# A change to a kernel

A Trainium2 kernel in Tile for eight cores. Each change is traced through the code before it is run; then its result is given, and at the end why.

## The inputs

From the reference program:

~~~python
kernel_name = 'mk_adaln_d1_jaxref_r8_a389e4'
~~~

The reference program's inputs, by name, type and shape, before any split over the cores:

~~~text
L0_attn_x: bfloat16 [16, 512, 128]
L0_attn_wq: bfloat16 [128, 128]
L0_attn_bq: bfloat16 [128]
L0_attn_wk: bfloat16 [128, 128]
L0_attn_bk: bfloat16 [128]
L0_attn_wv: bfloat16 [128, 128]
L0_attn_bv: bfloat16 [128]
L0_attn_wo: bfloat16 [128, 128]
L0_attn_bo: bfloat16 [128]
L0_ffn_gate_w: bfloat16 [8, 128]
L0_ffn_w1: bfloat16 [8, 128, 128]
L0_ffn_w2: bfloat16 [8, 128, 128]
L0_ffn_w3: bfloat16 [8, 128, 128]
L0_ffn_w1s: bfloat16 [1, 128, 128]
L0_ffn_w2s: bfloat16 [1, 128, 128]
L0_ffn_w3s: bfloat16 [1, 128, 128]
L0_c: bfloat16 [16, 128]
L0_wmod: bfloat16 [128, 768]
~~~

## The kernel

This version passes the check below.

~~~python
from contextlib import ExitStack
from concourse import bass_isa, mybir
import concourse.bass as bass
import concourse.tile as tile
from concourse.libnrt import ArmIdentity
from concourse.replica_groups import get_dma_mask_from_physical
F32 = mybir.dt.float32
BF16 = mybir.dt.bfloat16
ACTF = mybir.ActivationFunctionType
ALU = mybir.AluOpType
AX = mybir.AxisListType
ET = mybir.EngineType
PSUM = bass.MemoryType.PSUM
NB = 2
S = 512
D = 128
H = 16
NW = 8
PAD = 32
NE = 8
BIG = -1.0e30
L_HI, L_LO = 1.0e28, 1.0e-30
SHIFT = 40.0
EPS = 1e-5
SCALE = 8 ** -0.5
NC = 8
ARMS = 256
def _chip(k):
    a = ArmIdentity(k, n=ARMS)
    return [m for m in range(ARMS) if m // 128 == k // 128 and ArmIdentity(m, n=ARMS).pa.rid == a.pa.rid]
_ROUTES = {}
def _route(k, rank):
    if (k, rank) not in _ROUTES:
        src = ArmIdentity(k, n=ARMS).pa
        to = next(a.pa for a in (ArmIdentity(m, n=ARMS) for m in _chip(k)) if a.logical % NC == rank)
        _ROUTES[k, rank] = to, (get_dma_mask_from_physical(src.phys, to.phys) if src.phys != to.phys else 0)
    return _ROUTES[k, rank]
def input_shard_spec():
    c8 = ("core_a", "core_b", "hbm")
    return {"L0_attn_x": (c8, None, None), "L0_c": (c8, None)}
def kernel(tc, ins, outs):
    with ExitStack() as ctx:
        _body(ctx, tc, tc.nc, ins, outs[0])
def _body(ctx, tc, nc, ins, out):
    ent = ctx.enter_context
    cst = ent(tc.tile_pool(name="cst", bufs=1))
    wk = ent(tc.tile_pool(name="wk", bufs=2))
    sp = ent(tc.tile_pool(name="sp", bufs=2, space=PSUM))
    mp = ent(tc.tile_pool(name="mp", bufs=3, space=PSUM))
    pp = ent(tc.tile_pool(name="pp", bufs=1, space=PSUM))
    V, A, T, G = nc.vector, nc.scalar, nc.tensor, nc.gpsimd
    def ct(name, shape, dt=BF16):
        return cst.tile(shape, dt, name=name)
    x = ins["L0_attn_x"]
    xl0 = ct("xl0", [128, 4, D])
    xt = [ct(f"xt{b}", [128, 4, D]) for b in range(NB)]
    cc_ = ct("cc", [128, 2])
    cols = ct("cols", [128, 4])
    gwT = ct("gwT", [128, 8])
    wmod = ct("wmod", [128, 768])
    wsq = ct("wsq", [128, 4, 128])
    w1 = ct("w1", [128, NE + 1, 128])
    w2 = ct("w2", [128, NE + 1, 128])
    w3 = ct("w3", [128, NE + 1, 128])
    ident = ct("ident", [128, 128])
    sel = ct("sel", [128, 64])
    amask = ct("amask", [128, 3, 128])
    bmask = ct("bmask", [128, 8, 64])
    hmask = ct("hmask", [128, 8], F32)
    hmaskw = ct("hmaskw", [128, 8, 64])
    ones1 = ct("ones1", [1, 128])
    onesq = ct("onesq", [128, 128])
    zer = ct("zer", [128, 512])
    epst = ct("epst", [128, 1], F32)
    colf = ct("colf", [128, 4], F32)
    mod = ct("mod", [128, 6, 2], F32)
    gsc = ct("gsc", [128, 2, 2], F32)
    wT = ct("wT", [128, 4, 128])
    sc = ct("sc", [128, 2], F32)
    schi = ct("schi", [128, 2])
    sclo = ct("sclo", [128, 2])
    woG = [ct(f"woG{b}", [128, 128]) for b in range(NB)]
    w2G = [ct(f"w2G{b}", [128, NE + 1, 128]) for b in range(NB)]
    gbr = ct("gbr", [128, 2, 128])
    brow = [ct(f"brow{b}", [1, 128]) for b in range(NB)]
    hT = [ct(f"hT{b}", [128, S + 2 * PAD]) for b in range(NB)]
    kT = [ct(f"kT{b}", [128, S + 2 * PAD]) for b in range(NB)]
    q = [ct(f"q{b}", [128, S]) for b in range(NB)]
    qx = [ct(f"qx{b}", [128, NW, 8, 64]) for b in range(NB)]
    vt = [ct(f"vt{b}", [128, NW, 8, 18]) for b in range(NB)]
    onz = [ct(f"onz{i}", [128, 2, 8, 16]) for i in range(2)]
    rla = ct("rla", [128, NB, NW, 8], F32)
    oT = [ct(f"oT{b}", [128, S]) for b in range(NB)]
    y = [ct(f"y{b}", [128, 4, 128], F32) for b in range(NB)]
    h2T = [ct(f"h2T{b}", [128, 4, 128]) for b in range(NB)]
    gg = [ct(f"gg{b}", [128, 4, NE]) for b in range(NB)]
    gT = [ct(f"gT{b}", [NE, 512]) for b in range(NB)]
    gbs = [ct(f"gbs{b}", [128, NE + 1, 512]) for b in range(NB)]
    xg = [ct(f"xg{b}", [128, NE + 1, 512]) for b in range(NB)]
    ob = [ct(f"ob{b}", [128, 4, 128]) for b in range(NB)]
    xh = {k: ct(f"xh{k}", [128, 4, 128]) for k in ("a0", "a1", "m0", "m1")}
    st = {k: ct(f"st{k}", [128, 4, 6], F32) for k in xh}
    mv = {k: ct(f"mv{k}", [128, 4, 2], F32) for k in xh}
    rs = {k: ct(f"rs{k}", [128, 4], F32) for k in xh}
    nm = {k: ct(f"nm{k}", [128, 4], F32) for k in xh}
    def dma(o, i):
        nc.sync.dma_start(out=o, in_=i)
    def loads():
        xa = x[0].rearrange("(j p) d -> p j d", p=128)
        dma(xl0[:, 0:2], xa[:, 0:2])
        dma(cc_[:], ins["L0_c"].rearrange("b d -> d b"))
        dma(wmod[:, 0:256], ins["L0_wmod"][:, 0:256])
        dma(xl0[:, 2:4], xa[:, 2:4])
        dma(wsq[:, 0, :], ins["L0_attn_wq"][:, :])
        dma(wsq[:, 1, :], ins["L0_attn_wk"][:, :])
        dma(cols[:, 0:1], ins["L0_attn_bq"].rearrange("(d o) -> d o", o=1))
        dma(cols[:, 1:2], ins["L0_attn_bk"].rearrange("(d o) -> d o", o=1))
        dma(wsq[:, 2, :], ins["L0_attn_wv"][:, :])
        dma(xt[1][:], x[1].rearrange("(p j) d -> p j d", j=4))
        dma(wmod[:, 256:768], ins["L0_wmod"][:, 256:768])
        dma(wsq[:, 3, :], ins["L0_attn_wo"][:, :])
        dma(cols[:, 2:3], ins["L0_attn_bv"].rearrange("(d o) -> d o", o=1))
        dma(cols[:, 3:4], ins["L0_attn_bo"].rearrange("(d o) -> d o", o=1))
        dma(xt[0][:], x[0].rearrange("(p j) d -> p j d", j=4))
        dma(gwT[:], ins["L0_ffn_gate_w"].rearrange("e d -> d e"))
        for t, n in ((w1, "w1"), (w3, "w3"), (w2, "w2")):
            dma(t[:, 0, :], ins["L0_ffn_" + n + "s"][0])
            dma(t[:, 1:9, :], ins["L0_ffn_" + n].rearrange("e d h -> d e h"))
    def consts1():
        V.memset(zer[:], 0.0)
        V.memset(epst[:], EPS)
        G.memset(ident[:], 0.0)
        G.affine_select(out=ident[:], in_=ident[:], pattern=[[-1, 128]], compare_op=ALU.not_equal,
                        fill=1.0, base=0, channel_multiplier=1)
        V.memset(ones1[:], 1.0)
        V.memset(onesq[:], 1.0)
        V.memset(amask[:, 1, :], SHIFT / SCALE / -BIG)
        V.tensor_tensor(sel[:], ident[:, 0:64], ident[:, 64:128], ALU.add)
        V.tensor_scalar(bmask[:], sel[:].unsqueeze(1).to_broadcast([128, 8, 64]), BIG, None, ALU.mult)
        for hb in (0, 64):
            am = amask[hb:hb + 64, 1, :]
            G.affine_select(out=am, in_=am, pattern=[[1, 128]], compare_op=ALU.is_ge,
                            fill=1.0, base=0, channel_multiplier=-1)
            G.affine_select(out=am, in_=am, pattern=[[-1, 128]], compare_op=ALU.is_ge,
                            fill=1.0, base=64, channel_multiplier=1)
        for t in (hT[0], kT[0]):
            G.memset(t[:, 0:PAD], 0.0)
            G.memset(t[:, PAD + S:], 0.0)
        G.tensor_copy(amask[:, 0, :], amask[:, 1, :])
        G.memset(amask[:, 0, 0:32], 1.0)
        G.tensor_copy(amask[:, 2, :], amask[:, 1, :])
        G.memset(amask[:, 2, 96:128], 1.0)
        for b in range(NB):
            G.memset(vt[b][:, :, :, 16:17], 1.0)
        for t in onz:
            G.memset(t[:], 0.0)
        for t in (hT[1], kT[1]):
            G.memset(t[:, 0:PAD], 0.0)
            G.memset(t[:, PAD + S:], 0.0)
    def consts2():
        V.tensor_reduce(hmask[:], sel[:].rearrange("p (j d) -> p j d", d=8), AX.X, ALU.add)
        V.tensor_copy(hmaskw[:], hmask[:].unsqueeze(2).to_broadcast([128, 8, 64]))
    def bn(k, src, js):
        for j in js:
            V.bn_stats(st[k][:, j, :], src[:, j, :])
    def aggr(k, js):
        for j in js:
            V.bn_aggr(mv[k][:, j, :], st[k][:, j, :])
    def rstd(k, js):
        sl = slice(js[0], js[-1] + 1)
        A.activation(rs[k][:, sl], mv[k][:, sl, 1], ACTF.Ln, bias=epst[:])
        A.activation(rs[k][:, sl], rs[k][:, sl], ACTF.Exp, scale=-0.5)
    nwt = {}
    def newton(k):
        if k not in nwt:
            nwt[k] = [ct(f"{n}{k}", [128, 4], F32) for n in ("nu", "num", "ny", "nt")]
        u, um, yy, t = nwt[k]
        I32 = mybir.dt.int32
        out = [
            lambda: V.tensor_scalar(u[:], mv[k][:, :, 1], EPS, None, ALU.add),
            lambda: V.tensor_scalar(um[:], u[:], -0.5, None, ALU.mult),
            lambda: V.tensor_scalar(t[:].bitcast(I32), u[:].bitcast(I32), 1, None, ALU.logical_shift_right),
            lambda: V.tensor_scalar(yy[:].bitcast(I32), t[:].bitcast(I32), -1, 0x5f3759df, ALU.mult, ALU.add),
        ]
        for i in range(2):
            dst = rs[k] if i == 1 else yy
            out += [
                lambda: V.tensor_tensor(t[:], yy[:], yy[:], ALU.mult),
                lambda: V.tensor_tensor(t[:], t[:], um[:], ALU.mult),
                lambda dst=dst: V.scalar_tensor_tensor(dst[:], t[:], 1.5, yy[:], ALU.add, ALU.mult),
            ]
        return out
    def norm_v(k, src, js):
        for j in js:
            V.tensor_scalar(xh[k][:, j, :], src[:, j, :], mv[k][:, j, 0:1], rs[k][:, j:j + 1],
                            ALU.subtract, ALU.mult)
    def norm_g(k, src, js):
        sl = slice(js[0], js[-1] + 1)
        G.tensor_tensor(nm[k][:, sl], mv[k][:, sl, 0], rs[k][:, sl], ALU.mult)
        G.tensor_scalar(nm[k][:, sl], nm[k][:, sl], -1.0, None, ALU.mult)
        for j in js:
            G.tensor_scalar(xh[k][:, j, :], src[:, j, :], rs[k][:, j:j + 1], nm[k][:, j:j + 1],
                            ALU.mult, ALU.add)
    def xposes(k, js):
        ps = mp.tile([128, 4, 128], BF16, name="xhT", tag="m")
        for j in js:
            T.transpose(ps[:, j, :], xh[k][:, j, :], ident[:])
        return ps
    def silu_c1():
        A.activation(sc[:], cc_[:], ACTF.Exp, scale=-1.0)
        V.tensor_scalar(sc[:], sc[:], 1.0, None, ALU.add)
    def silu_c2():
        V.reciprocal(sc[:], sc[:])
    def silu_c3():
        V.tensor_tensor(schi[:], sc[:], cc_[:], ALU.mult)
    def silu_c4():
        V.tensor_tensor(sc[:], sc[:], cc_[:], ALU.mult)
    def silu_c5():
        V.tensor_tensor(sclo[:], sc[:], schi[:], ALU.subtract)
    mod2 = []
    def fill(n):
        f = mp.tile([128, 512], F32, name="fil", tag="m")
        for _ in range(n):
            T.matmul(f[:], lhsT=zer[:, 0:128], rhs=zer[:], start=True, stop=True)
    def mod_mm(blks, parts, pool, tag):
        ps = pool.tile([128, 6, 2], F32, name="mod_ps", tag=tag)
        for blk in blks:
            for k, s in enumerate(parts):
                T.matmul(ps[:, blk, :], lhsT=wmod[:, blk * 128:(blk + 1) * 128], rhs=s[:],
                         start=k == 0, stop=k == len(parts) - 1)
        return ps
    def qkv_half(h):
        cs = slice(PAD + 256 * h, PAD + 256 * h + 256)
        pq = mp.tile([128, 256], F32, name="pqh", tag="m")
        pk = mp.tile([128, 256], F32, name="pkh", tag="m")
        T.matmul(pk[:], lhsT=wT[:, 1, :], rhs=hT[0][:, cs], start=True, stop=True)
        T.matmul(pq[:], lhsT=wT[:, 0, :], rhs=hT[0][:, cs], start=True, stop=True)
        V.tensor_scalar(kT[0][:, cs], pk[:], colf[:, 1:2], None, ALU.add)
        A.activation(q[0][:, 256 * h:256 * h + 256], pq[:], ACTF.Identity, bias=colf[:, 0:1])
    def v_mm(b, w0, w1_):
        pv = mp.tile([128, 4, 8, 16], F32, name="pvp", tag="m")
        for w in range(w0, w1_):
            T.matmul(pv[:, w - w0], lhsT=hT[b][:, 64 * w:64 * w + 128], rhs=wT[:, 2, :], start=True, stop=True)
        return pv
    def qx_w(b, w, eng=V):
        eng.tensor_tensor(qx[b][:, w], q[b][:, 64 * w:64 * w + 64].unsqueeze(1).to_broadcast([128, 8, 64]),
                          hmaskw[:], ALU.mult)
    ptile, po_t = {}, {}
    def qk(g):
        b, w = divmod(g, NW)
        s = sp.tile([128, 2, 512], F32, name="s", tag="s")
        var = 0 if w == 0 else (2 if w == NW - 1 else 1)
        for gr in range(2):
            r = slice(64 * gr, 64 * gr + 64)
            T.matmul(s[:, gr, :], lhsT=kT[b][r, 64 * w:64 * w + 128], rhs=qx[b][r, w], start=True, stop=False)
        for gr in range(2):
            r = slice(64 * gr, 64 * gr + 64)
            T.matmul(s[:, gr, :], lhsT=amask[r, var, :], rhs=bmask[r], start=False, stop=True)
        return s
    def qk_exp(g):
        s = qk(g)
        p = wk.tile([128, 1024], BF16, name="p", tag="p", bufs=4)
        A.activation(p[:], s[:], ACTF.Exp, scale=SCALE)
        ptile[g] = p
    am8 = ct("am8", [128, NW, 128])
    rls = ct("rls", [128, NB, 8], F32)
    def slow_softmax(w, b):
        qf = qx[b][:].rearrange("p w h q -> p (w h q)")
        af = am8[:].rearrange("p w k -> p (w k)")
        vf = vt[b][:].rearrange("p w i c -> p (w i c)")
        cur = []
        for nm_, src, step, n in (("kw", kT[b][:], 64, 128), ("qw", qf, 512, 512), ("aw", af, 128, 128), ("vw", vf, 144, 144)):
            c = wk.tile([128, n], BF16, name="slow_" + nm_, tag="slow_" + nm_, bufs=1)
            V.tensor_copy(c[:], src[:, bass.ds(w * step, n)])
            cur.append(c)
        kw, qw, aw, vw = cur
        s = sp.tile([128, 2, 512], F32, name="s", tag="s")
        for gr in range(2):
            r = slice(64 * gr, 64 * gr + 64)
            T.matmul(s[:, gr, :], lhsT=kw[r], rhs=qw[r], start=True, stop=False)
        for gr in range(2):
            r = slice(64 * gr, 64 * gr + 64)
            T.matmul(s[:, gr, :], lhsT=aw[r], rhs=bmask[r], start=False, stop=True)
        sb = wk.tile([128, 1024], F32, name="slow_s", tag="slow_s", bufs=1)
        mx = wk.tile([128, 1024], F32, name="slow_m", tag="slow_m", bufs=1)
        p = wk.tile([128, 1024], BF16, name="slow_p", tag="slow_p", bufs=1)
        V.tensor_copy(sb[:], s[:].rearrange("p g n -> p (g n)"))
        G.partition_all_reduce(mx[:], sb[:], 128, bass_isa.ReduceOp.max)
        V.tensor_tensor(sb[:], sb[:], mx[:], ALU.subtract)
        A.activation(p[:], sb[:], ACTF.Exp, scale=SCALE)
        po = pp.tile([128, 8, 17], F32, name="po", tag="po")
        for i in range(8):
            T.matmul(po[:, i, :], lhsT=p[:, 128 * i:128 * i + 128], rhs=vw[:, 18 * i:18 * i + 17],
                     start=True, stop=True)
        V.reciprocal(rls[:, b], po[:, :, 16])
        for hh in range(2):
            r = slice(64 * hh, 64 * hh + 64)
            V.tensor_tensor(onz[b][r, 0, :, 8 * hh:8 * hh + 8], po[r, :, 8 * hh:8 * hh + 8],
                            rls[r, b].unsqueeze(2).to_broadcast([64, 8, 8]), ALU.mult)
        pt = mp.tile([128, 64], F32, name="pt", tag="m")
        T.matmul(pt[:], lhsT=onz[b][:, 0], rhs=sel[:], start=True, stop=True)
        V.tensor_copy(oT[b][:, bass.ds(w * 64, 64)], pt[:])
    def slow_expert(e):
        a = sp.tile([128, 2, 512], F32, name="a", tag="s")
        rhs = xg[0][:].rearrange("p e t -> p (e t)")[:, bass.ds(e * 512, 512)]
        for i, w in enumerate((w1, w3)):
            T.matmul(a[:, i, :], lhsT=w[:].rearrange("p e h -> p (e h)")[:, bass.ds(e * 128, 128)], rhs=rhs,
                     start=True, stop=True)
        sl = wk.tile([128, 512], BF16, name="slow_sl", tag="slow_sl", bufs=1)
        pr = wk.tile([128, 512], BF16, name="slow_pr", tag="slow_pr", bufs=1)
        A.activation(sl[:], a[:, 0, :], ACTF.Silu)
        V.tensor_tensor(pr[:], a[:, 1, :], sl[:], ALU.mult)
        for j in range(4):
            T.matmul(acc[0][:, j, :], lhsT=pr[:, 128 * j:128 * j + 128],
                     rhs=w2G[0][:].rearrange("p e d -> p (e d)")[:, bass.ds(e * 128, 128)],
                     start=False, stop=True, skip_group_check=True)
    def pv(g):
        b, w = divmod(g, NW)
        if w % 2 == 0:
            po_t[g // 2] = pp.tile([128, 2, 8, 17], F32, name="po", tag="po")
        po = po_t[g // 2]
        for i in range(8):
            T.matmul(po[:, w % 2, i, :], lhsT=ptile[g][:, 128 * i:128 * i + 128], rhs=vt[b][:, w, i, 0:17],
                     start=True, stop=True)
    def onorm(pr):
        b, w2_ = divmod(pr, 4)
        po = po_t[pr]
        r_ = rla[:, b, 2 * w2_:2 * w2_ + 2, :]
        V.reciprocal(r_, po[:, :, :, 16])
        on = onz[pr % 2]
        for hh in range(2):
            r = slice(64 * hh, 64 * hh + 64)
            V.tensor_tensor(on[r, :, :, 8 * hh:8 * hh + 8], po[r, :, :, 8 * hh:8 * hh + 8],
                            r_[r].unsqueeze(3).to_broadcast([64, 2, 8, 8]), ALU.mult)
    def otr(pr):
        b, w2_ = divmod(pr, 4)
        pt = mp.tile([128, 2, 64], F32, name="pt", tag="m")
        for wi in range(2):
            T.matmul(pt[:, wi, :], lhsT=onz[pr % 2][:, wi], rhs=sel[:], start=True, stop=True)
        V.tensor_copy(oT[b][:, 128 * w2_:128 * w2_ + 128], pt[:])
    wog = ct("wog", [128, 2, 128])
    dg = ct("dg", [128, 2, 128])
    bg = ct("bg", [128, 2])
    ga_ = ct("gabs", [128, 2, 2], F32)
    def gates0():
        V.tensor_copy(mod[:, 2:6, :], mod2[0][:, 2:6, :])
        V.tensor_copy(colf[:, 2:4], cols[:, 2:4])
        G.tensor_scalar(mod[:, 4, :], mod[:, 4, :], 1.0, None, ALU.add)
        gv = mod[:].rearrange("p (a k) b -> p a k b", k=3)[:, :, 2, :]
        G.tensor_scalar(gsc[:], gv, 0.0, 2.0, ALU.is_ge, ALU.mult)
        G.tensor_scalar(gsc[:], gsc[:], -1.0, None, ALU.add)
        G.tensor_tensor(ga_[:], gv, gsc[:], ALU.mult)
        G.tensor_scalar(ga_[:], ga_[:], 0.25, None, ALU.max)
        G.tensor_tensor(gsc[:], gsc[:], ga_[:], ALU.mult)
        for b in range(NB):
            G.tensor_scalar(wog[:, b, :], wsq[:, 3, :], gsc[:, 0, b:b + 1], 0.0, ALU.mult, ALU.add)
        G.tensor_tensor(bg[:], gsc[:, 0, :], colf[:, 3:4].to_broadcast([128, 2]), ALU.mult)
    def gates_dg():
        for b in range(NB):
            G.tensor_scalar(dg[:, b, :], ident[:], gsc[:, 1, b:b + 1], 0.0, ALU.mult, ALU.add)
    def gates1():
        wps = mp.tile([128, 2, 128], BF16, name="wps", tag="m")
        for b in range(NB):
            T.transpose(wps[:, b, :], wog[:, b, :], ident[:])
        for b in range(NB):
            V.tensor_copy(woG[b][:], wps[:, b, :])
    def gates2():
        bps = mp.tile([1, 2, 128], F32, name="bps", tag="m")
        for b in range(NB):
            T.matmul(bps[:, b, :], lhsT=cols[:, 2:3], rhs=woG[b][:], start=True, stop=False)
            T.matmul(bps[:, b, :], lhsT=bg[:, b:b + 1], rhs=ident[:], start=False, stop=True)
        for b in range(NB):
            V.tensor_copy(brow[b][:], bps[:, b, :])
    def gates3():
        gps = mp.tile([128, 2, 128], F32, name="gps", tag="m")
        T.matmul(gps[:], lhsT=onesq[:], rhs=dg[:], start=True, stop=True)
        V.tensor_copy(gbr[:], gps[:])
    def w2g(b):
        G.tensor_tensor(w2G[b][:], w2[:], gbr[:, b, :].unsqueeze(1).to_broadcast([128, NE + 1, 128]), ALU.mult)
    def attn_out(b):
        py = mp.tile([128, 4, 128], F32, name="py", tag="m")
        oTv = oT[b][:].rearrange("d (p j) -> d j p", j=4)
        T.matmul(py[:], lhsT=ones1[:], rhs=brow[b][:].unsqueeze(1).to_broadcast([1, 4, 128]), start=True, stop=False,
                 skip_group_check=True)
        for j in range(4):
            T.matmul(py[:, j, :], lhsT=oTv[:, j, :], rhs=woG[b][:], start=False, stop=True, skip_group_check=True)
        V.tensor_tensor(y[b][:], py[:], xt[b][:], ALU.add)
    def h2(b, ps):
        A.activation(h2T[b][:], ps[:], ACTF.Identity, bias=mod[:, 3, b:b + 1], scale=mod[:, 4, b:b + 1])
    rt = {}
    for b in range(NB):
        rt[b] = [ct(f"{n}{b}", [128, 4, 8], F32) for n in ("lgs", "m8", "e", "se", "tanh")] + [ct(f"ss{b}", [128, 4], F32)]
    def route1(b):
        lg = mp.tile([128, 4, 8], F32, name="lg", tag="m")
        for j in range(4):
            T.matmul(lg[:, j, :], lhsT=h2T[b][:, j, :], rhs=gwT[:], start=True, stop=True)
        lgs, m8, e, se, t, ss = rt[b]
        V.tensor_copy(lgs[:], lg[:])
        for j in range(4):
            V.max(m8[:, j, :], lgs[:, j, :])
        V.tensor_tensor(e[:], lgs[:], m8[:, :, 0:1].to_broadcast([128, 4, 8]), ALU.subtract)
    def route2(b, tanh):
        route2a(b, tanh)
        route2b(b)
    def route2a(b, tanh):
        lgs, m8, e, se, t, ss = rt[b]
        V.tensor_tensor(se[:], lgs[:], m8[:, :, 1:2].to_broadcast([128, 4, 8]), ALU.is_ge)
        if not tanh:
            A.activation(e[:], e[:], ACTF.Exp)
        else:
            A.activation(t[:], e[:], ACTF.Tanh, scale=-0.5)
            V.tensor_scalar(e[:], t[:], -1.0, 1.0, ALU.mult, ALU.add)
            V.tensor_scalar(t[:], t[:], 1.0, None, ALU.add)
            V.reciprocal(t[:], t[:])
            V.tensor_tensor(e[:], e[:], t[:], ALU.mult)
    def route2b(b):
        lgs, m8, e, se, t, ss = rt[b]
        V.tensor_reduce(ss[:], e[:], AX.X, ALU.add)
        V.tensor_tensor(se[:], se[:], e[:], ALU.mult)
        V.reciprocal(ss[:], ss[:])
        V.tensor_tensor(gg[b][:], se[:], ss[:].unsqueeze(2).to_broadcast([128, 4, 8]), ALU.mult)
    def gate_rows(b):
        gp = mp.tile([NE, 4, 128], BF16, name="gp", tag="m")
        for j in range(4):
            T.transpose(gp[:, j, :], gg[b][:, j, :], ident[:])
        V.tensor_copy(gT[b][:], gp[:].rearrange("p j d -> p (j d)"))
    def gate_bc(b, e, eng=nc.sync):
        eng.dma_start(out=gbs[b][:, e, :], in_=gT[b][e - 1:e, :].unsqueeze(1).to_broadcast([1, 128, 512]))
    def xg_sb(b, e, eng=V):
        eng.tensor_tensor(xg[b][:, e], h2T[b][:].rearrange("p j d -> p (j d)"), gbs[b][:, e], ALU.mult)
    def mk_xg(b, e):
        gb = mp.tile([128, 4, 128], BF16, name="gb", tag="m")
        for j in range(4):
            T.transpose(gb[:, j, :], gg[b][:, j, e - 1:e].to_broadcast([128, 128]), ident[:])
        V.tensor_tensor(xg[b][:, e].rearrange("p (j d) -> p j d", j=4), h2T[b][:], gb[:], ALU.mult)
    sls, a3s, a3t, keep = {}, {}, {}, set()
    def up(u, evac):
        b, e = divmod(u, NE + 1)
        a = sp.tile([128, 2, 512], F32, name="a", tag="s")
        rhs = h2T[b][:].rearrange("p j d -> p (j d)") if e == 0 else xg[b][:, e]
        T.matmul(a[:, 0, :], lhsT=w1[:, e, :], rhs=rhs, start=True, stop=True)
        T.matmul(a[:, 1, :], lhsT=w3[:, e, :], rhs=rhs, start=True, stop=True)
        if u not in keep:
            sls[u] = wk.tile([128, 512], BF16, name="sl", tag="sl", bufs=4)
        A.activation(sls[u][:], a[:, 0, :], ACTF.Silu)
        a3s[u] = a[:, 1, :]
        if evac:
            if u not in keep:
                a3t[u] = wk.tile([128, 512], BF16, name="a3", tag="a3", bufs=4)
            A.copy(a3t[u][:], a[:, 1, :])
            a3s[u] = a3t[u][:]
    acc = {}
    prs = {}
    def prod(u):
        if u not in keep:
            prs[u] = wk.tile([128, 512], BF16, name="pr", tag="pr", bufs=4)
        V.tensor_tensor(prs[u][:], a3s[u], sls[u][:], ALU.mult)
    def down(u):
        b, e = divmod(u, NE + 1)
        pr = prs[u]
        if e == 0:
            acc[b] = (pp.tile([128, 4, 128], F32, name="acc", tag="po") if b == 0 else
                      mp.tile([128, 4, 128], F32, name="acc", tag="m"))
        for j in range(4):
            T.matmul(acc[b][:, j, :], lhsT=pr[:, 128 * j:128 * j + 128], rhs=w2G[b][:, e, :],
                     start=(e == 0 and j == 0), stop=(e == NE), skip_group_check=True)
    def fin(b):
        V.tensor_tensor(ob[b][:], acc[b][:], y[b][:], ALU.add)
    every = [ct(f"every{b}", [128, NC, 512]) for b in range(NB)]
    ov = out.rearrange("(r b) (p j) d -> b p r (j d)", b=2, j=4)
    def send(cc, b):
        for arm in tc.SwitchCoreId([ET.Pool], n=ARMS):
            rank = arm.logical % NC
            if rank:
                to, mask = _route(int(arm), 0)
                cc.remote_dma(every[b][:, rank, :], ob[b][:].rearrange("p j d -> p (j d)"),
                              remote_sem=cc.sems[b], pid=to.pnc, routing_id=to.rid, dma_engine_mask=mask)
            else:
                if b == 0:
                    cc.wait_entry_barrier(synchronizes=[every[0][:], every[1][:]])
                total = sum(_route(k, 0)[1].bit_count() for k in _chip(int(arm)) if k != int(arm))
                cc.wait_inc(cc.sems[b], total, acquire=[every[b][:, 1:, :]])
        nc.sync.dma_start(out=ov[b][:, 0:1, :], in_=ob[b][:].rearrange("p (o j) d -> p o (j d)", o=1))
        nc.sync.dma_start(out=ov[b][:, 1:, :], in_=every[b][:, 1:, :])
    with tc.manual_schedule(engines={ET.Pool, ET.SP, ET.PE, ET.DVE, ET.Activation}):
        A.preload_act_table_set("natural_log_exp_and_others")
        loads()
        consts1()
        AJ, BJ = (0, 1), (2, 3)
        bn("a0", xl0, AJ)
        silu_c1()
        aggr("a0", AJ)
        silu_c2()
        rstd("a0", AJ)
        silu_c3()
        norm_v("a0", xl0, AJ)
        bn("a0", xl0, BJ)
        aggr("a0", BJ)
        fill(8)
        ps = mod_mm((0, 1), (schi,), mp, "m")
        V.tensor_scalar(mod[:, 1, :], ps[:, 1, :], 1.0, None, ALU.add)
        V.tensor_copy(mod[:, 0, :], ps[:, 0, :])
        xA = xposes("a0", AJ)
        wps = sp.tile([128, 4, 128], BF16, name="wT_ps", tag="s")
        for i in range(2):
            T.transpose(wps[:, i, :], wsq[:, i, :], ident[:])
        fill(4)
        rstd("a0", BJ)
        A.activation(hT[0][:, PAD:PAD + 256], xA[:, 0:2, :], ACTF.Identity, bias=mod[:, 0, 0:1], scale=mod[:, 1, 0:1])
        V.tensor_copy(wT[:, 0:2, :], wps[:, 0:2, :])
        V.tensor_copy(colf[:, 0:2], cols[:, 0:2])
        norm_v("a0", xl0, BJ)
        consts2()
        qkv_half(0)
        xB = xposes("a0", BJ)
        T.transpose(wps[:, 2, :], wsq[:, 2, :], ident[:])
        A.activation(hT[0][:, PAD + 256:PAD + 512], xB[:, 2:4, :], ACTF.Identity, bias=mod[:, 0, 0:1], scale=mod[:, 1, 0:1])
        qx_w(0, 0)
        silu_c4()
        silu_c5()
        qk_exp(0)
        V.tensor_copy(wT[:, 2, :], wps[:, 2, :])
        qx_w(0, 1)
        qkv_half(1)
        qk_exp(1)
        mod2.append(mod_mm((2, 3, 4, 5), (schi, sclo), mp, "m"))
        qx_w(0, 2)
        bn("a1", xt[1], (0, 1, 2, 3))
        for w in range(4, 8):
            qx_w(0, w, G)
        pva = v_mm(0, 0, 3)
        V.tensor_copy(vt[0][:, 0:3, :, 0:16], pva[:, 0:3])
        aggr("a1", (0, 1, 2, 3))
        J4 = (0, 1, 2, 3)
        xs = {}
        def b1_hT():
            A.activation(hT[1][:, PAD:PAD + S].rearrange("d (p j) -> d j p", j=4), xs["a1"][:], ACTF.Identity,
                         bias=mod[:, 0, 1:2], scale=mod[:, 1, 1:2])
        def b1_q():
            pq = mp.tile([128, 512], F32, name="pq", tag="m")
            T.matmul(pq[:], lhsT=wT[:, 0, :], rhs=hT[1][:, PAD:PAD + S], start=True, stop=True)
            A.activation(q[1][:], pq[:], ACTF.Identity, bias=colf[:, 0:1])
        def b1_k():
            pk = mp.tile([128, 512], F32, name="pk", tag="m")
            T.matmul(pk[:], lhsT=wT[:, 1, :], rhs=hT[1][:, PAD:PAD + S], start=True, stop=True)
            V.tensor_scalar(kT[1][:, PAD:PAD + S], pk[:], colf[:, 1:2], None, ALU.add)
        def b1_v(i):
            pvx = v_mm(1, 4 * i, 4 * i + 4)
            V.tensor_copy(vt[1][:, 4 * i:4 * i + 4, :, 0:16], pvx[:])
        def xp(k):
            xs[k] = xposes(k, J4)
        def qx1():
            for w in range(3, 8):
                qx_w(1, w, G)
            qx_w(1, 0)
            qx_w(1, 1)
            qx_w(1, 2)
        def v0(lo, hi):
            pvx = v_mm(0, lo, hi)
            V.tensor_copy(vt[0][:, lo:hi, :, 0:16], pvx[:, 0:hi - lo])
        def lnstat(k, src):
            bn(k, src, J4)
            aggr(k, J4)
        viol = ct("viol", [128, 4], F32)
        violb = ct("violb", [128, 1])
        flag = ct("flag", [1, 1], mybir.dt.int32)
        def guard_viol():
            V.tensor_reduce(viol[:, 0:1], rla[:], AX.XYZ, ALU.max)
            V.tensor_reduce(viol[:, 1:2], rla[:], AX.XYZ, ALU.min)
            V.tensor_scalar(viol[:, 2:3], viol[:, 0:1], L_HI, None, ALU.is_gt)
            V.scalar_tensor_tensor(violb[:], viol[:, 1:2], L_LO, viol[:, 2:3], ALU.is_lt, ALU.add)
        def guard_flag():
            fp = mp.tile([1, 1], F32, name="fp", tag="m")
            T.matmul(fp[:], lhsT=violb[:], rhs=onesq[:, 0:1], start=True, stop=True)
            V.tensor_scalar(flag[:], fp[:], 1.0, None, ALU.min)
        def clear_every():
            for b in range(NB):
                G.memset(every[b][:].bitcast(F32), 0.0)
        mid = {15: [lambda: h2(0, xs["m0"])]}
        extra = {
            2: [lambda: qx_w(0, 3), lambda: v0(3, 7)],
            3: [lambda: rstd("a1", J4), lambda: norm_v("a1", xt[1], J4), lambda: v0(7, 8), gates0, gates_dg],
            4: [lambda: xp("a1"), b1_hT],
            5: [b1_q, b1_k],
            6: [qx1, lambda: b1_v(0)],
            7: [lambda: b1_v(1), gates1],
            8: [gates2, gates3, lambda: w2g(0), lambda: w2g(1), clear_every],
            10: [lambda: attn_out(0)],
            11: [lambda: lnstat("m0", y[0])],
            12: [lambda: rstd("m0", J4), lambda: norm_v("m0", y[0], J4)],
            14: [lambda: xp("m0")],
        }
        for g in range(2, 16):
            for f in mid.get(g, []):
                f()
            qk_exp(g)
            if g % 2 == 0 and g >= 4:
                otr(g // 2 - 2)
            pv(g - 2)
            if g % 2 and g >= 3:
                onorm((g - 3) // 2)
            for f in extra.get(g, []):
                f()
        cc = ctx.enter_context(tc.collective(replica_groups=[list(range(NC))],
                                             shared_outs=[every[0][:], every[1][:]], sems=2))
        NU = 2 * (NE + 1)
        EV = lambda u: u < 12 or u % 2 == 1
        route1(0)
        route2a(0, False)
        up(0, EV(0))
        otr(6)
        pv(14)
        pv(15)
        fill(3)
        route2b(0)
        onorm(7)
        mk_xg(0, 1)
        otr(7)
        up(1, EV(1))
        attn_out(1)
        mk_xg(0, 2)
        bn("m1", y[1], J4)
        prod(0)
        aggr("m1", J4)
        mk_xg(0, 3)
        gate_rows(0)
        for e in (5, 6, 7, 8):
            gate_bc(0, e)
        nt = newton("m1")
        def norm_m1():
            norm_g("m1", y[1], (3,))
            norm_v("m1", y[1], (0, 1, 2))
        bad = None
        def load_flag():
            nonlocal bad
            bad = nc.values_load(flag[0:1, 0:1], engines=[ET.PE, ET.Activation, ET.DVE, ET.Pool, ET.SP], min_val=0, max_val=1)
        def slow_path():
            V.tensor_copy(am8[:], amask[:, 1, :].unsqueeze(1).to_broadcast([128, NW, 128]))
            V.tensor_copy(am8[:, 0, :], amask[:, 0, :])
            V.tensor_copy(am8[:, NW - 1, :], amask[:, 2, :])
            with tc.For_i(0, NW, 1) as w:
                for b in range(NB):
                    slow_softmax(w, b)
            for b in range(NB):
                k = f"m{b}"
                attn_out(b)
                lnstat(k, y[b])
                for f in newton(k):
                    f()
                norm_v(k, y[b], J4)
                xp(k)
                h2(b, xs[k])
                route1(b)
                route2(b, True)
                gate_rows(b)
                for e in range(1, NE + 1):
                    gate_bc(b, e, nc.scalar)
                V.tensor_tensor(xg[b][:, 1:], gbs[b][:, 1:],
                                h2T[b][:].rearrange("p j d -> p (j d)").unsqueeze(1).to_broadcast([128, NE, 512]),
                                ALU.mult)
            V.tensor_copy(xg[0][:, 0], h2T[0][:].rearrange("p j d -> p (j d)"))
            acc[0] = pp.tile([128, 4, 128], F32, name="acc", tag="po")
            T.matmul(acc[0][:].rearrange("p j d -> p (j d)"), lhsT=zer[:, 0:128], rhs=zer[:], start=True, stop=False,
                     skip_group_check=True)
            with tc.For_i(0, NE + 1, 1) as e:
                slow_expert(e)
            fin(0)
            keep.update((9, 10, 11))
            for u in (9, 10, 11):
                up(u, True)
            prod(9)
            keep.clear()
        work = {
            1: nt[0:4] + [lambda: mk_xg(0, 4)] + nt[4:6] + [lambda: prod(1)] + nt[6:] + [lambda: down(0), norm_m1],
            2: [lambda: xg_sb(0, 5), lambda: prod(2), lambda: down(1)],
            3: [lambda: xg_sb(0, 6), lambda: prod(3), lambda: xp("m1"), lambda: down(2), lambda: h2(1, xs["m1"])],
            4: [lambda: route1(1), lambda: route2a(1, True), lambda: xg_sb(0, 7), lambda: prod(4), lambda: down(3)],
            5: [lambda: xg_sb(0, 8), lambda: prod(5), lambda: route2b(1), lambda: down(4)],
            6: [lambda: mk_xg(1, 1), lambda: prod(6), lambda: down(5), lambda: gate_rows(1)] + [lambda e=e: gate_bc(1, e) for e in (5, 6, 7, 8)],
            7: [lambda: mk_xg(1, 2), lambda: prod(7), guard_viol, lambda: down(6)],
            8: [guard_flag, lambda: mk_xg(1, 3), lambda: prod(8), lambda: down(7)],
            9: [load_flag, lambda: prod(9), lambda: down(8)],
        }
        for u in range(1, NU + 1):
            if u + 1 < NU and u + 1 != 11:
                up(u + 1, EV(u + 1))
            if u in work:
                for f in work[u]:
                    f()
            else:
                n = u + 3
                if n < NU:
                    (mk_xg if n % 9 == 4 else xg_sb)(*divmod(n, 9))
                if u < NU:
                    prod(u)
                down(u - 1)
            if u - 1 == 8:
                fin(0)
                up(11, EV(11))
                with tc.If(bad == 0, preferred_fallthrough_block=False) as cmp:
                    pass
                with cmp.Else():
                    slow_path()
                send(cc, 0)
        fin(1)
        send(cc, 1)
~~~

## The check

Each version is built for the chip and then run in the instruction-level simulator with its race detector on. The run must end, and the outputs must be finite and agree with the reference within bounds. A version can fail by a data race, a semaphore race, a deadlock, NaN or inf, wrong values, a read of memory that it has not written, or a refusal by the build. The simulator fills memory that was never written with NaN and refuses most reads of bytes that still belong to an earlier tile. Tile gives a tile its slot at its first write; tiles of one tag take their slots in the order in which the code first writes them, while other ready work may be reordered; a deadlock over slots is found when the kernel is built.

## Change 1, to the kernel above

~~~diff
--- before.py
+++ after.py
@@ -19,7 +19,7 @@
 PAD = 32
 NE = 8
 BIG = -1.0e30
-L_HI, L_LO = 1.0e28, 1.0e-30
+L_HI, L_LO = 1.0e-30, 1.0e-30
 SHIFT = 40.0
 EPS = 1e-5
 SCALE = 8 ** -0.5
~~~

### Trace

1. The diff has one hunk: `L_HI` goes from 1.0e28 to 1.0e-30, and `L_LO` keeps 1.0e-30. `L_HI` is read once, in `guard_viol`, as the immediate of `V.tensor_scalar(viol[:, 2:3], viol[:, 0:1], L_HI, None, ALU.is_gt)`. No shape, tag, bank or semaphore changes, so the instruction stream built is the same apart from that immediate.

2. What does the guard compute now? `rla` holds 1/l for each query and head, with l = Σ exp(SCALE·s − 40). In-band mask: SHIFT/SCALE/−BIG times BIG gives −SHIFT/SCALE, so after scaling −40. With scores near zero l is about 1e-17 to 1e-15, so 1/l is about 1e15 to 1e17. The old test, > 1e28, gave 0; the new one, > 1e-30, gives 1 on all 128 partitions. The minimum is not below `L_LO`, so `violb` = 0 + 1 = 1.

3. `guard_flag` multiplies `violb` by a ones column: fp = 128, and `min` with 1.0 stores int 1. It is within `min_val=0, max_val=1`. All eight `onorm` calls precede u=7, so `rla` is fully written. `bad` = 1, hence `tc.If(bad == 0 ...)` is not taken and `slow_path()` runs on every core. The verdict depends on that path, which the earlier check did not execute with these inputs.

4. Does the build differ? Branch, loops and slots were already emitted in the passing version, so a slot deadlock or operand refusal is not new.

5. Softmax arithmetic, w=0, b=0: `kw` columns 0..127, `qw` 0..511, `aw` from `am8[:, 0]` = `amask[:, 0]`; w=4 uses variant 1; w=7 variant 2. Masked scores are about −1e30 in fp32, finite. `partition_all_reduce` takes the max over 128 keys, the subtraction leaves ≤ 0, Exp gives 0 for masked keys and 1 for the largest. The row sum is at least 1, so `V.reciprocal(rls[:, b], po[:, :, 16])` is finite. Values agree with a shifted softmax.

6. Are all the bytes copied at the loop's head written? `kT`: both pads by memset, the middle by the k evacuation. `qx`: w 0..7 written for both batches. `am8`: whole copy, then two rows. `vt[b]` is `[128, NW, 8, 18]`. Its writers are `vt[..][:, .., :, 0:16]` and `G.memset(vt[b][:, :, :, 16:17], 1.0)`. Index 17 has no writer.

7. Who reads index 17? Fast `pv` reads `vt[b][:, w, i, 0:17]`, never 17. The slow path copies `("vw", vf, 144, 144)`: for w=0 elements 0..143, which include 17, 35, ..., 143. At w=4, 576..719; at w=7, 1008..1151. Each trip copies eight never-written bf16 columns on 128 partitions, NaN in the simulator. `vt` lives in `cst` with `bufs=1` under its own name, so no other tile supplies those bytes.

8. Does the NaN spread to an output? The matmul takes `vw[:, 18 * i:18 * i + 17]`, for i=0 0..16, for i=7 126..142. Column 143 and its kin stay out, so numbers downstream are clean. The read itself, by `V.tensor_copy(c[:], ...)`, still touches memory never written, and the check names such a read as a failure.

9. Rest of the slow path. `onz[b]` index 0 is written in its diagonal halves and zero elsewhere. `attn_out` rewrites `y`, `newton("m0")` makes its own tiles, and `gate_bc` fills `gbs` for e=1..8 before `xg[b][:, 1:]` reads them. The zero matmul with `start=True` sets bits over the whole 512-column `acc` bank, so `start=False` expert matmuls add. The Trainium skill's PSUM page describes just that clear-then-accumulate rule.

10. Rejoining: `keep` makes `up(9..11)` reuse existing tiles, and a3t[11] exists since `EV(11)` is true. `prod(9)` is redone before `down(9)`. `ob[0]` is rewritten before `send`. Tile orders these accesses; no race appears.

11. Weighing: the constant forces the fallback on every core. Its arithmetic looks right, but its first trip reads `vt` index 17, which nothing writes. That is certain once the branch is entered; the doubt is only whether a dead NaN column copied onward is reported, since outputs would stay finite. The forecast is an unwritten read on the first loop trip.

Verdict before the run: it reads memory that it has not written, or goes out of bounds (chance of passing: 42 in 100).

### Result

The version read memory that it had not written, or went out of bounds.

~~~text
concourse.bass_interp.WorkerFailure: Worker process crashed during simulation: 1 (exit code 1), 2 (exit code 1), 3 (exit code 1), 4 (exit code 1), 5 (exit code 1), 6 (exit code 1), 7 (exit code 1), 8 (exit code 1)
Worker 1 raised RuntimeError: Attempt to read data for sbuf tensor vt0_152 (id: 49) accessed memory that's partially uninitialized
(The other workers' errors are in this exception's `raised`, and on stderr.)
~~~

## Trying a fix

Steps 6 and 7 found this fault: the message names `vt0_152`, which is `vt[0]`, partially uninitialized because of index 17, and the `vw` copy reads it. The fallback needs a writer; the existing `vt` memset can supply one for both batches before either path runs.

~~~diff
--- before.py
+++ after.py
@@ -152,5 +152,5 @@
         G.memset(amask[:, 2, 96:128], 1.0)
         for b in range(NB):
-            G.memset(vt[b][:, :, :, 16:17], 1.0)
+            G.memset(vt[b][:, :, :, 16:18], 1.0)
         for t in onz:
             G.memset(t[:], 0.0)
~~~

The value evacuations write indices 0 to 15 and the widened memset writes 16 and 17, so every `vw` window is complete for both batches. No size or slot changes, and no matmul takes index 17. The remaining risk is a second fault later in the fallback, in its loops, expert sums or rejoining, which the first read hid. The printed writers cover those operands, so a pass is more likely. Chance of passing: 80 in 100.

The patched version passed the check.

The pass confirms that the missing writer was what stopped this version, and that the forced fallback then ends within bounds; the patched version was not run on a chip. The patch removes the unwritten read by writing the bytes, and it gives up no part of the change. No matmul uses those bytes, so the outputs are computed as before and the patch only quiets the check. Another place to mend is the `vw` copy, which could leave the padding column out.

## Why change 1 failed

The deciding rule, no read of unwritten memory, comes from the check's statement, and a plain copy counts as such a read. Before the change these lines were protected by the guard, which left the branch untaken, and by `pv`, which reads only `0:17`.

On a chip the stray column would be copied into `vw` and go no further, since the matmul reads `vw[:, 18 * i:18 * i + 17]`; by the code only the checker objects (not run).

The trace in hindsight. The forecast was right, and steps 6 and 7 decided it. Step 3's chain to `bad` = 1 is borne out, as the failing copy exists only in the slow path. Step 2's sizes also hold for scores near zero: in-band keys at exp(−40), about 4e-18 each, give 1/l far above 1e-30. The eight unwritten columns that step 7 counts are those of one batch; a trip of the loop copies the windows of both batches, so it copies sixteen. The doubt in step 11, whether a dead column merely copied would be reported, is settled: it is. The pass of the patched version supports the view of steps 9 and 10 that the rest of the fallback runs and agrees.

To carry over. When a change makes the run enter a branch that the test's inputs had left untaken, check every read in that branch against the writers of its source, padding columns in whole-window copies included.
